# A change to a kernel

A Trainium2 kernel in Tile for eight cores. Each change is traced through the code before it is run; then its result is given, and at the end why.

## The inputs

From the reference program:

~~~python
kernel_name = 'mk_xattn_ffn_d1_seqx_r4_076a68'
~~~

The reference program's inputs, by name, type and shape, before any split over the cores:

~~~text
x: bfloat16 [4, 512, 1024]
ctx_4096: bfloat16 [4, 64, 1024]
L0_xattn_Wq: bfloat16 [1536, 1024]
L0_xattn_Wk: bfloat16 [384, 1024]
L0_xattn_Wv: bfloat16 [384, 1024]
L0_xattn_Wo: bfloat16 [1024, 1536]
L0_ffn_gate_w: bfloat16 [1024, 8]
L0_ffn_up_w: bfloat16 [1024, 2048]
L0_ffn_down_w: bfloat16 [2048, 1024]
L0_ffn_fc1_w: bfloat16 [1024, 512]
L0_ffn_fc2_w: bfloat16 [512, 1024]
L0_ffn_expert_w: bfloat16 [512, 512]
L0_ffn_ln_gamma: bfloat16 [1024]
L0_ffn_ln_beta: bfloat16 [1024]
~~~

## The kernel

This version passes the check below.

~~~python
from concourse import mybir
import concourse.bass as bass
from concourse.masks import make_identity
from concourse.replica_groups import get_cc_xor_peer_info
BF = mybir.dt.bfloat16
F32 = mybir.dt.float32
I32 = mybir.dt.int32
ALU = mybir.AluOpType
AF = mybir.ActivationFunctionType
POOL = mybir.EngineType.Pool
PE, SP = mybir.EngineType.PE, mybir.EngineType.SP
EPS = 1e-5
SCALE = 96.0 ** -0.5
ALL = [list(range(8))]
ARMS = 256
SAFE_LO, SAFE_HI = 1e-30, 1e30
def input_shard_spec():
    return {
        "x": (("core_a", "core_b"), "hbm", None),
        "ctx_4096": (("core_a", "core_b"), "hbm", None),
    }
def route(arm, xor):
    p = get_cc_xor_peer_info(arm.logical, xor, node_id_4=arm.node_id_4)
    return dict(pid=p.peer_pid, routing_id=p.peer_routing_id, dma_engine_mask=p.peer_dma_mask)
def kernel(tc, ins, outs):
    nc = tc.nc
    x, ctx = ins["x"], ins["ctx_4096"]
    Wq, Wk, Wv, Wo = (ins["L0_xattn_" + n] for n in ("Wq", "Wk", "Wv", "Wo"))
    gate_w, up_w, down_w, fc1_w, fc2_w, exp_w, gamma, beta = (
        ins["L0_ffn_" + n]
        for n in ("gate_w", "up_w", "down_w", "fc1_w", "fc2_w", "expert_w", "ln_gamma", "ln_beta")
    )
    out = outs[0]
    with (
        tc.sbuf_pool(name="w", bufs=1) as wp,
        tc.sbuf_pool(name="a", bufs=1) as ap,
        tc.sbuf_pool(name="t", bufs=2) as tp,
        tc.psum_pool(name="psb", bufs=2) as psb,
        tc.psum_pool(name="pss", bufs=4) as pss,
        tc.manual_schedule(engines={PE, SP}),
    ):
        wsrc = wp.tile([128, 512], BF, name="wsrc")
        nc.vector.memset(wsrc[:], 0.0)
        eps = wp.tile([128, 1], F32, name="eps")
        nc.vector.memset(eps[:], EPS)
        warm = pss.tile([128, 512], F32, name="sm")
        for _ in range(11):
            nc.tensor.matmul(warm[:], lhsT=wsrc[:, :128], rhs=wsrc[:], start=True, stop=True)
        wdst = wp.tile([128, 1], F32, name="wdst")
        nc.scalar.activation(wdst[:], eps[:], AF.Sqrt)
        xo = ap.tile([128, 2, 1024], BF, name="xo")
        for t in range(2):
            for n in range(2):
                cs = slice(n * 512, n * 512 + 512)
                (nc.sync if n == 0 else nc.scalar).dma_start(out=xo[:, t, cs], in_=x[0, t * 128 : t * 128 + 128, cs])
        hT = ap.tile([128, 8, 288], BF, name="hT")
        nc.sync.dma_start_transpose(out=hT[:, :, 256:288], in_=ctx[0])
        def load_T(w, rows, name, tag=None, width=None, cuts=()):
            n = w.shape[1] // 128
            full = wp.tile([128, width or n * rows], BF, name=name, tag=tag or name)
            t = full[:, : n * rows].rearrange("p (k r) -> p k r", r=rows)
            wfull[name] = full
            for a, b in zip((0,) + cuts, cuts + (rows,)):
                nc.sync.dma_start_transpose(out=t[:, :, a:b], in_=w[a:b, :])
                marks.append(t[0:1, 0, b - 1 : b])
            return t
        def load_N(w, name, pieces=1, tag=None):
            n = w.shape[0] // 128
            t = wp.tile([128, n, w.shape[1]], BF, name=name, tag=tag or name)
            for i in range(pieces):
                a, b = i * n // pieces, (i + 1) * n // pieces
                nc.sync.dma_start(out=t[:, a:b, :], in_=w[a * 128 : b * 128, :].rearrange("(k p) n -> p k n", p=128))
            return t
        wfull, marks = {}, []
        WkT = load_T(Wk, 384, "WkT")
        WvT = load_T(Wv, 384, "WvT")
        WqT = load_T(Wq, 1536, "WqT", tag="bigA", width=16384, cuts=(384, 768))
        ident = wp.tile([128, 128], BF, name="ident")
        make_identity(nc, ident[:])
        onef = wp.tile([128, 1], F32, name="onef")
        nc.vector.memset(onef[:], 1.0)
        ones = wp.tile([128, 128], BF, name="ones")
        nc.gpsimd.memset(ones[:], 1.0)
        V = nc.vector
        def rsqrt(var, r):
            nc.scalar.activation(r, var, AF.Sqrt, bias=eps[:, 0:1])
            V.reciprocal(r, r)
        def ln_stats(srcs):
            st = tp.tile([128, len(srcs), 6], F32, name="st")
            for i, s in enumerate(srcs):
                V.bn_stats(out=st[:, i, :], in_=s)
            mv = tp.tile([128, 2], F32, name="mv")
            V.bn_aggr(out=mv[:], in_=st[:].rearrange("p a b -> p (a b)"))
            r = tp.tile([128, 1], F32, name="r")
            rsqrt(mv[:, 1:2], r[:])
            return mv, r
        cnt = [0]
        def evac(o, i):
            cnt[0] += 1
            (nc.vector.tensor_copy if cnt[0] % 2 else nc.scalar.copy)(o, i)
        def ln(src):
            mv, r = ln_stats([src[:, :512], src[:, 512:]])
            xn = tp.tile([128, 1024], BF, name="xn")
            V.tensor_scalar(
                out=xn[:], in0=src, scalar1=mv[:, 0:1], scalar2=r[:, 0:1], op0=ALU.subtract, op1=ALU.mult
            )
            return xn
        def tr(xn, dst, cp=evac):
            for g in range(2):
                pt = pss.tile([128, 4, 128], BF, name="sm")
                for j in range(4):
                    nc.tensor.transpose(pt[:, j, :], xn[:, (4 * g + j) * 128 : (4 * g + j + 1) * 128], ident[:])
                cp(dst[:, 4 * g : 4 * g + 4, :], pt[:])
        for t in range(2):
            tr(ln(xo[:, t, :]), hT[:, :, t * 128 : (t + 1) * 128])
        PIECES = [(0, 0, 96, 0, 0), (0, 96, 32, 1, 0), (1, 0, 32, 1, 32), (1, 32, 32, 1, 64), (1, 64, 64, 2, 0),
                  (2, 0, 32, 2, 64), (2, 32, 32, 3, 0), (2, 64, 32, 3, 32), (2, 96, 32, 3, 64)]
        def proj96(WT, base, dst, n, w, dve):
            ps = pss.tile([128, 512], F32, name="sm")
            for k in range(8):
                nc.tensor.matmul(
                    ps[:, :n],
                    lhsT=WT[:, k, base + 128 * w : base + 128 * w + 128],
                    rhs=hT[:, k, 0:n],
                    start=(k == 0),
                    stop=(k == 7),
                )
            for tl, p0, c, h, d0 in PIECES:
                if tl == w:
                    (nc.vector.tensor_copy if h in dve else nc.scalar.copy)(dst[d0 : d0 + c, h, 0:n], ps[p0 : p0 + c, :n])
        kT = ap.tile([96, 4, 288], BF, name="kT")
        kO = ap.tile([96, 4, 288], BF, name="kO")
        vT = ap.tile([128, 2, 4, 97], BF, name="vT")
        vO = ap.tile([128, 2, 4, 97], BF, name="vO")
        vC = ap.tile([128, 4, 97], BF, name="vC")
        for w in range(3):
            proj96(WkT, 0, kT, 288, w, (0, 2))
        nc.gpsimd.memset(vT[:, :, :, 96:97], 1.0)
        nc.gpsimd.memset(vC[:], 0.0)
        for g in range(4):
            lo = 32 * (g % 2)
            nc.gpsimd.memset(vC[lo : lo + 32, g, 96:97], 1.0)
        for t in range(2):
            ps = pss.tile([128, 512], F32, name="sm")
            for k in range(8):
                nc.tensor.matmul(
                    ps[:, :384], lhsT=hT[:, k, t * 128 : (t + 1) * 128], rhs=WvT[:, k, :], start=(k == 0), stop=(k == 7)
                )
            evac(vT[:, t, :, 0:96], ps[:, :384].rearrange("p (h d) -> p h d", d=96))
        ps = pss.tile([128, 512], F32, name="sm")
        for k in range(8):
            for g in range(4):
                nc.tensor.matmul(
                    ps[32 * g : 32 * g + 32, :96],
                    lhsT=hT[:, k, 256:288],
                    rhs=WvT[:, k, 96 * g : 96 * g + 96],
                    start=(k == 0),
                    stop=(k == 7),
                    tile_position=(0, 32 * g),
                )
        for g in range(4):
            lo = 32 * (g % 2)
            evac(vC[lo : lo + 32, g, 0:96], ps[32 * g : 32 * g + 32, :96])
        nc.scalar.activation(wdst[0:96, :], kT[:, 3, 0:1], AF.Exp)
        for m in marks:
            nc.gpsimd.tensor_copy(kO[0:1, 0, 0:1], m[0:1])
        with tc.collective(replica_groups=ALL, shared_outs=[kO[:], vO[:], vC[64:128]], sems=2, alternate_barrier_sems=True) as cc:
            for arm in tc.SwitchCoreId([POOL], n=ARMS):
                r = route(arm, 1)
                n = r["dma_engine_mask"].bit_count()
                cc.remote_dma(kO[:], kT[:], remote_sem=cc.sems[0], **r)
                cc.remote_dma(vC[64:128], vC[0:64], remote_sem=cc.sems[1], **r)
                cc.remote_dma(vO[:], vT[:], remote_sem=cc.sems[1], **r)
                cc.wait_inc(cc.sems[0], n, acquire=[kO[:]])
                cc.wait_inc(cc.sems[1], 2 * n, acquire=[vO[:], vC[64:128]])
        wfull["WoT"] = wp.tile([128, 16384], BF, name="WoT", tag="bigB")
        WoT = wfull["WoT"][:, :12288].rearrange("p (k r) -> p k r", r=1024)
        nc.gpsimd.tensor_copy(WoT[0:1, 0, 0:1], kO[0:1, 0, 0:1])
        nc.gpsimd.tensor_copy(WoT[0:1, 0, 0:1], vO[0:1, 0, 0, 0:1])
        for a in (0, 512):
            nc.sync.dma_start_transpose(out=WoT[:, :, a : a + 512], in_=Wo[a : a + 512, :])
        nc.gpsimd.memset(wfull["WoT"][:, 12288:16384], 0.0)
        up = wp.tile([128, 8, 2048], BF, name="up")
        fc1 = wp.tile([128, 8, 512], BF, name="fc1")
        nc.sync.dma_start(out=fc1[:], in_=fc1_w[:, :].rearrange("(k p) n -> p k n", p=128))
        gw = load_N(gate_w, "gw")
        for i in range(2):
            nc.sync.dma_start(
                out=up[:, 4 * i : 4 * i + 4, :], in_=up_w[512 * i : 512 * i + 512, :].rearrange("(k p) n -> p k n", p=128)
            )
        ex = load_N(exp_w, "ex")
        fc2 = load_N(fc2_w, "fc2")
        gb = wp.tile([128, 2, 1024], BF, name="gb", tag="WvT")
        gam, bet = gb[:, 0, :], gb[:, 1, :]
        gs = {f: ap.tile([128, 1024 // f], BF, name="gs%d" % f) for f in (4,)}
        nc.sync.dma_start(out=gam, in_=gamma[:].unsqueeze(0).to_broadcast([128, 1024]))
        nc.sync.dma_start(out=bet, in_=beta[:].unsqueeze(0).to_broadcast([128, 1024]))
        for f, g in gs.items():
            n, w = 128 // f, 1024 // f
            for j in range(f):
                nc.sync.dma_start(
                    out=g[n * j : n * j + n, :], in_=gamma[w * j : w * j + w].unsqueeze(0).to_broadcast([n, w])
                )
        dn = load_N(down_w, "dn", 2, tag="bigA")
        qT = ap.tile([128, 16, 256], BF, name="qT")[0:96]
        oT = ap.tile([128, 12, 256], BF, name="oT")
        rcs = ap.tile([128, 32], F32, name="rcs")
        P, PT, OB = {}, {}, {}
        def Q(g, w):
            proj96(WqT, 384 * g, qT[:, 4 * g : 4 * g + 4, :], 256, w, ((0, 2), (0, 1, 2), range(4), range(4))[g])
        def S(g, t):
            if t % 2 == 0:
                P[g, t // 2] = tp.tile([128, 2, 1024], BF, name="P", bufs=6)
            src = kT if t < 2 else kO
            ps = psb.tile([128, 2, 512], F32, name="big")
            for j in range(2):
                nc.tensor.matmul(
                    ps[:, j, :],
                    lhsT=src[:, g, (t % 2) * 128 : (t % 2) * 128 + 128],
                    rhs=qT[:, 4 * g + 2 * j : 4 * g + 2 * j + 2, :],
                    start=True,
                    stop=True,
                )
            nc.scalar.activation(P[g, t // 2][:, t % 2, :], ps[:].rearrange("p a b -> p (a b)"), AF.Exp, scale=SCALE)
        def T(g0):
            pt = PT[g0] = PT[g0 + 1] = tp.tile([128, 1024], BF, name="pt")
            ps = psb.tile([128, 2, 512], F32, name="big")
            for j in range(2):
                for i in range(4):
                    g = g0 + i % 2
                    nc.tensor.matmul(
                        ps[32 * i : 32 * i + 32, j, :],
                        lhsT=(kT if i < 2 else kO)[:, g, 256:288],
                        rhs=qT[:, 4 * g + 2 * j : 4 * g + 2 * j + 2, :],
                        start=True,
                        stop=True,
                        tile_position=(0, 32 * i),
                    )
            nc.scalar.activation(pt[:], ps[:].rearrange("p a b -> p (a b)"), AF.Exp, scale=SCALE)
        def AV(g, q):
            ps = pss.tile([128, 512], F32, name="sm")
            for h in range(4):
                c0 = h * 256 + q * 128
                o = ps[:, h * 97 : h * 97 + 97]
                for t in range(4):
                    vv = (vT if t < 2 else vO)[:, t % 2, g, :]
                    nc.tensor.matmul(
                        o, lhsT=P[g, t // 2][:, t % 2, c0 : c0 + 128], rhs=vv, start=(t == 0), stop=False
                    )
                nc.tensor.matmul(o, lhsT=PT[g][:, c0 : c0 + 128], rhs=vC[:, g, :], start=False, stop=True)
            pv = ps[:, 0:388].rearrange("p (h d) -> p h d", d=97)
            rc = rcs[:, 8 * g + 4 * q : 8 * g + 4 * q + 4].unsqueeze(2)
            nc.vector.reciprocal(rc, pv[:, :, 96:97])
            ob = OB[g, q] = tp.tile([128, 384], BF, name="ob", bufs=3)
            nc.vector.tensor_tensor(
                out=ob[:].rearrange("p (h d) -> p h d", d=96),
                in0=pv[:, :, 0:96],
                in1=rc.to_broadcast([128, 4, 96]),
                op=ALU.mult,
            )
        def OT(g, q):
            pt2 = pss.tile([128, 3, 128], BF, name="sm")
            for j in range(3):
                nc.tensor.transpose(pt2[:, j, :], OB[g, q][:, 128 * j : 128 * j + 128], ident[:])
            V.tensor_copy(oT[:, 3 * g : 3 * g + 3, q * 128 : q * 128 + 128], pt2[:])
        Q(0, 0), Q(0, 1), Q(0, 2)
        Q(1, 0), Q(1, 1), S(0, 0), Q(1, 2), S(0, 1)
        Q(2, 0), Q(2, 1), S(1, 0), Q(2, 2), S(1, 1), Q(3, 0)
        T(0), S(0, 2), Q(3, 1), S(0, 3), Q(3, 2), S(1, 2), AV(0, 0), S(1, 3), AV(0, 1), OT(0, 0)
        S(2, 0), OT(0, 1), AV(1, 0), S(2, 1), S(2, 2), AV(1, 1), S(2, 3), OT(1, 0), T(2), OT(1, 1)
        S(3, 0), AV(2, 0), S(3, 1), AV(2, 1), S(3, 2), OT(2, 0), S(3, 3), OT(2, 1)
        okm = ap.tile([128, 2, 32], F32, name="okm")
        bad = ap.tile([1, 1], I32, name="bad")
        def guard():
            V.tensor_scalar(out=okm[:, 0, :], in0=rcs[:], scalar1=SAFE_LO, scalar2=None, op0=ALU.is_gt)
            V.scalar_tensor_tensor(
                out=okm[:, 1, :], in0=rcs[:], scalar=SAFE_HI, in1=okm[:, 0, :], op0=ALU.is_lt, op1=ALU.mult
            )
        def guard_sum():
            ps = pss.tile([128, 512], F32, name="sm")
            nc.tensor.matmul(ps[0:1, 0:32], lhsT=onef[:], rhs=okm[:, 1, :], start=True, stop=True)
            n = tp.tile([1, 1], F32, name="nok")
            V.tensor_reduce(out=n[:], in_=ps[0:1, 0:32], axis=mybir.AxisListType.X, op=ALU.add)
            V.tensor_scalar(out=bad[:], in0=n[:], scalar1=4095.5, scalar2=None, op0=ALU.is_lt)
        def flat(t):
            return t.rearrange("p a b -> p (a b)")
        def exact_attention():
            qf, kf, of = flat(qT[:]), flat(kT[:]), flat(kO[:])
            vf = [t.rearrange("p a b -> p (a b)") for t in (vT[:, 0], vT[:, 1], vC[:], vO[:, 0], vO[:, 1])]
            o4 = oT[:].rearrange("p (g j) c -> p g j c", j=3)
            with tc.For_i(0, 4, 2) as g0, tc.For_i(0, 256, 128) as q0:
                obs = [tp.tile([128, 384], BF, name="ob", bufs=3) for _ in range(2)]
                with tc.For_i(0, 4, 1) as h:
                    for par in range(2):
                        g = g0 + par
                        ps = [pss.tile([128, 512], F32, name="sm") for _ in range(2)]
                        ql = qf[:, bass.ds(g * 1024 + q0 + h * 256, 128)]
                        nc.tensor.matmul(ps[0][:, :288], lhsT=ql, rhs=kf[:, bass.ds(g * 288, 288)], start=True, stop=True)
                        nc.tensor.matmul(ps[1][:, :288], lhsT=ql, rhs=of[:, bass.ds(g * 288, 288)], start=True, stop=True)
                        mx = tp.tile([128, 3], F32, name="mx")
                        V.tensor_reduce(out=mx[:, 0:1], in_=ps[0][:, :288], axis=mybir.AxisListType.X, op=ALU.max)
                        V.tensor_reduce(out=mx[:, 1:2], in_=ps[1][:, :288], axis=mybir.AxisListType.X, op=ALU.max)
                        V.tensor_tensor(out=mx[:, 2:3], in0=mx[:, 0:1], in1=mx[:, 1:2], op=ALU.max)
                        V.tensor_scalar(out=mx[:, 2:3], in0=mx[:, 2:3], scalar1=-SCALE, scalar2=None, op0=ALU.mult)
                        pf = tp.tile([128, 2048], BF, name="pf", tag="P", bufs=6)
                        p, pT = pf[:, 0:640], pf[:, 640:1280].rearrange("p (t q) -> p t q", t=5)
                        c = 256 + 32 * par
                        V.memset(p[:, 256:384], 0.0)
                        for o, i in (
                            (p[:, 0:256], ps[0][:, :256]),
                            (p[:, c : c + 32], ps[0][:, 256:288]),
                            (p[:, c + 64 : c + 96], ps[1][:, 256:288]),
                            (p[:, 384:640], ps[1][:, :256]),
                        ):
                            nc.scalar.activation(o, i, AF.Exp, bias=mx[:, 2:3], scale=SCALE)
                        for t0, n in ((0, 3), (3, 2)):
                            pt = pss.tile([128, 4, 128], BF, name="sm")
                            for t in range(n):
                                nc.tensor.transpose(pt[:, t, :], p[:, (t0 + t) * 128 : (t0 + t + 1) * 128], ident[:])
                            V.tensor_copy(pT[:, t0 : t0 + n, :], pt[:, 0:n, :])
                        po = pss.tile([128, 512], F32, name="sm")
                        for t, v in enumerate(vf):
                            nc.tensor.matmul(
                                po[:, :97], lhsT=pT[:, t, :], rhs=v[:, bass.ds(g * 97, 97)], start=(t == 0), stop=(t == 4)
                            )
                        rc = tp.tile([128, 1], F32, name="rc1")
                        V.reciprocal(rc[:], po[:, 96:97])
                        V.tensor_scalar(
                            out=obs[par][:, bass.ds(h * 96, 96)],
                            in0=po[:, 0:96],
                            scalar1=rc[:, 0:1],
                            scalar2=None,
                            op0=ALU.mult,
                        )
                for par in range(2):
                    pt2 = pss.tile([128, 3, 128], BF, name="sm")
                    for j in range(3):
                        nc.tensor.transpose(pt2[:, j, :], obs[par][:, 128 * j : 128 * j + 128], ident[:])
                    V.tensor_copy(o4[:, bass.ds(g0 + par, 1), :, bass.ds(q0, 128)], pt2[:].unsqueeze(1))
        x1 = [tp.tile([128, 1024], F32, name="x1", tag="P", bufs=6) for _ in range(2)]
        nT = ap.tile([128, 8, 256], BF, name="nT", tag="hT")
        rwb = ap.tile([128, 256], F32, name="rwb")
        xn2 = [None, None]
        def wo(q, ps, n, cs):
            for c in cs:
                nc.tensor.matmul(
                    ps,
                    lhsT=oT[:, c, q * 128 : q * 128 + 128],
                    rhs=WoT[:, c, n * 512 : n * 512 + 512],
                    start=(c == 0),
                    stop=(c == 11),
                )
        st2 = [tp.tile([128, 2, 6], F32, name="st2") for _ in range(2)]
        def add_x(q, ps, n):
            cs = slice(n * 512, n * 512 + 512)
            V.tensor_tensor(out=x1[q][:, cs], in0=ps, in1=xo[:, q, cs], op=ALU.add)
            V.bn_stats(out=st2[q][:, n, :], in_=x1[q][:, cs])
        def ln2(q):
            mv = tp.tile([128, 2], F32, name="mv")
            V.bn_aggr(out=mv[:], in_=st2[q][:].rearrange("p a b -> p (a b)"))
            r = tp.tile([128, 1], F32, name="r")
            rsqrt(mv[:, 1:2], r[:])
            xn2[q] = tp.tile([128, 1024], BF, name="xn")
            V.tensor_scalar(
                out=xn2[q][:], in0=x1[q][:], scalar1=mv[:, 0:1], scalar2=r[:, 0:1], op0=ALU.subtract, op1=ALU.mult
            )
        def bank():
            return psb.tile([128, 2, 512], F32, name="big")[:, 0, :]
        pw = [bank(), bank()]
        wo(0, pw[0], 0, range(6))
        AV(3, 0), AV(3, 1)
        guard()
        wo(0, pw[0], 0, range(6, 9))
        wo(0, pw[1], 1, range(3))
        OT(3, 0)
        guard_sum()
        wo(0, pw[1], 1, range(3, 6))
        wo(0, pw[0], 0, range(9, 12))
        OT(3, 1)
        wo(0, pw[1], 1, range(6, 12))
        flag = nc.values_load(bad[:], min_val=0, max_val=1)
        with tc.If(flag == 1):
            exact_attention()
            for n in range(2):
                wo(0, pw[n], n, range(1))
            with tc.For_i(1, 11, 1) as c:
                for n in range(2):
                    nc.tensor.matmul(
                        pw[n],
                        lhsT=flat(oT[:])[:, bass.ds(c * 256, 128)],
                        rhs=flat(WoT)[:, bass.ds(c * 1024 + n * 512, 512)],
                        start=False,
                        stop=False,
                    )
            for n in range(2):
                wo(0, pw[n], n, range(11, 12))
        for n in range(2):
            add_x(0, pw[n], n)
        ln2(0)
        pw = [pss.tile([128, 512], F32, name="sm")[:] for _ in range(2)]
        for c in range(0, 9, 3):
            for n in range(2):
                wo(1, pw[n], n, range(c, c + 3))
        tr(xn2[0], nT[:, :, 0:128])
        for n in range(2):
            wo(1, pw[n], n, range(9, 12))
        for n in range(2):
            add_x(1, pw[n], n)
        ln2(1)
        ev = wfull["WoT"]
        GROUPS = [(0, 1), (128, 4), (160, 4), (192, 4), (224, 4)]
        sizes = [8192 // f for _, f in GROUPS]
        evs = [
            ev[:, sum(sizes[:i]) : sum(sizes[: i + 1])].rearrange("p (s c) -> p s c", s=8) for i in range(5)
        ]
        xe = wp.tile([128, 2, 4, 256], BF, name="xe", tag="WkT")
        xl, eo = xe[:, 0], xe[:, 1]
        xbc = ap.tile([128, 2048], BF, name="xbc", tag="qT")
        res = [xbc[:, sum(sizes[:i]) // 8 : sum(sizes[: i + 1]) // 8] for i in range(5)]
        pms, msk = {}, {}
        for f in (4,):
            n = 128 // f
            pms[f] = ap.tile([128, 128], F32, name="pm%d" % f)
            msk[f] = ap.tile([128, f, 6], F32, name="msk%d" % f)
            nc.gpsimd.memset(msk[f][:], 0.0)
            for i in range(f):
                nc.gpsimd.memset(msk[f][n * i : n * i + n, i, :], 1.0)
                for j in range(f):
                    nc.gpsimd.tensor_copy(
                        pms[f][n * i : n * i + n, n * j : n * j + n], ident[n * i : n * i + n, n * i : n * i + n]
                    )
        def residual(i):
            r0, f = GROUPS[i]
            n, w, t, p = 128 // f, 1024 // f, r0 // 128, r0 % 128
            for j in range(f):
                nc.gpsimd.tensor_tensor(
                    out=res[i][n * j : n * j + n, :],
                    in0=x1[t][p : p + n, w * j : w * j + w],
                    in1=bet[p : p + n, w * j : w * j + w],
                    op=ALU.add,
                )
        def gate(q):
            rows = slice(q * 128, q * 128 + 128)
            ps = pss.tile([128, 512], F32, name="sm")
            for k in range(8):
                nc.tensor.matmul(ps[:, :8], lhsT=nT[:, k, rows], rhs=gw[:, k, :], start=(k == 0), stop=(k == 7))
            m8 = tp.tile([128, 8], F32, name="m8")
            V.max(out=m8[:], in_=ps[:, :8])
            rw = tp.tile([128, 1], F32, name="rw")
            V.tensor_tensor(out=rw[:], in0=m8[:, 0:1], in1=m8[:, 1:2], op=ALU.add)
            dg = tp.tile([128, 2, 128], BF, name="dg")
            V.tensor_scalar(out=dg[:, 0, :], in0=ident[:], scalar1=rw[:, 0:1], scalar2=None, op0=ALU.mult)
            V.scalar_tensor_tensor(
                out=dg[:, 1, :], in0=ident[:], scalar=rw[:, 0:1], in1=dg[:, 0, :], op0=ALU.mult, op1=ALU.subtract
            )
            return dg
        def lat1(q):
            rows = slice(q * 128, q * 128 + 128)
            ps = pss.tile([128, 4, 128], F32, name="sm")
            for m in range(4):
                for k in range(8):
                    nc.tensor.matmul(
                        ps[:, m, :],
                        lhsT=fc1[:, k, m * 128 : m * 128 + 128],
                        rhs=nT[:, k, rows],
                        start=(k == 0),
                        stop=(k == 7),
                    )
            nc.scalar.copy(xl[:, :, rows], ps[:])
        def lat2(q, dg):
            rows = slice(q * 128, q * 128 + 128)
            ps2 = pss.tile([128, 512], F32, name="sm")
            for j in range(2):
                nc.tensor.matmul(ps2[:, :128], lhsT=ones[:], rhs=dg[:, j, :], start=(j == 0), stop=(j == 1))
            nc.scalar.copy(rwb[:, rows], ps2[:, :128])
            ps = pss.tile([128, 4, 128], F32, name="sm")
            for m in range(4):
                for k in range(4):
                    nc.tensor.matmul(
                        ps[:, m, :],
                        lhsT=ex[:, k, m * 128 : m * 128 + 128],
                        rhs=xl[:, k, rows],
                        start=(k == 0),
                        stop=(k == 3),
                    )
            V.tensor_tensor(
                out=eo[:, :, rows],
                in0=ps[:],
                in1=rwb[:, rows].unsqueeze(1).to_broadcast([128, 4, 128]),
                op=ALU.mult,
            )
        def upj(q, h, i4):
            rows = slice(q * 128, q * 128 + 128)
            ps = pss.tile([128, 4, 128], F32, name="sm")
            for i in range(4):
                for k in range(8):
                    nc.tensor.matmul(
                        ps[:, i, :],
                        lhsT=up[:, k, (4 * i4 + i) * 128 : (4 * i4 + i + 1) * 128],
                        rhs=nT[:, k, rows],
                        start=(k == 0),
                        stop=(k == 7),
                    )
            r = tp.tile([128, 4, 128], BF, name="relu")
            nc.scalar.activation(r[:], ps[:], AF.Relu)
            V.tensor_tensor(out=h[:, 4 * i4 : 4 * i4 + 4, :], in0=r[:], in1=r[:], op=ALU.mult)
        def out_rows(i, hook=None):
            r0, f = GROUPS[i]
            n, w, t, p = 128 // f, 1024 // f, r0 // 128, r0 % 128
            halves = 2 if f == 1 else 1
            w2 = 512 if f == 1 else w
            st = tp.tile([128, 2, 6], F32, name="st")
            pp = []
            for b in range(halves):
                ps = pss.tile([128, 512], F32, name="sm")
                for m in range(20):
                    if m == 10 and hook:
                        hook()
                    l, wt = (eo[:, m, r0 : r0 + n], fc2[:, m, :]) if m < 4 else (h[t][:, m - 4, p : p + n], dn[:, m - 4, :])
                    for j in range(f):
                        nc.tensor.matmul(
                            ps[n * j : n * j + n, :w2],
                            lhsT=l,
                            rhs=wt[:, (b + j) * w2 : (b + j + 1) * w2],
                            start=(m == 0),
                            stop=(m == 19),
                            **({"tile_position": (0, n * j)} if f == 4 else {}),
                        )
                V.bn_stats(out=st[:, b, :], in_=ps[:, :w2])
                pp.append(ps)
            return st, pp, w2
        def finish(i, st, pp, w2):
            f = GROUPS[i][1]
            mv = tp.tile([128, 2], F32, name="mv")
            if f == 1:
                gm = gam
                V.bn_aggr(out=mv[:], in_=st[:].rearrange("p a b -> p (a b)"))
            else:
                gm = gs[f]
                sm = tp.tile([128, f, 6], F32, name="sm%d" % f)
                V.tensor_tensor(out=sm[:], in0=msk[f][:], in1=st[:, 0:1, :].to_broadcast([128, f, 6]), op=ALU.mult)
                pc = pss.tile([128, 512], F32, name="sm")
                nc.tensor.matmul(
                    pc[:, 0 : 6 * f], lhsT=pms[f][:], rhs=sm[:].rearrange("p a b -> p (a b)"), start=True, stop=True
                )
                V.bn_aggr(out=mv[:], in_=pc[:, 0 : 6 * f])
            mean, var = mv[:, 0:1], mv[:, 1:2]
            r = tp.tile([128, 1], F32, name="r")
            t1 = []
            for b, ps in enumerate(pp):
                z = tp.tile([128, 512], BF, name="z")
                V.scalar_tensor_tensor(
                    out=z[:, :w2], in0=ps[:, :w2], scalar=mean, in1=gm[:, b * w2 : b * w2 + w2], op0=ALU.subtract, op1=ALU.mult
                )
                t1.append(z)
            rsqrt(var, r[:])
            for b, z in enumerate(t1):
                cs = slice(b * w2, b * w2 + w2)
                V.scalar_tensor_tensor(
                    out=evs[i][:, 0, cs], in0=z[:, :w2], scalar=r[:, 0:1], in1=res[i][:, cs], op0=ALU.mult, op1=ALU.add
                )
        def send(cc):
            for arm in tc.SwitchCoreId([POOL], n=ARMS):
                rank = arm.logical % 8
                if rank:
                    for i, view in enumerate(evs):
                        cc.remote_dma(view[:, rank, :], view[:, 0, :], remote_sem=cc.sems[i], **route(arm, rank))
        def receive(cc, i):
            for arm in tc.SwitchCoreId([POOL], n=ARMS):
                if arm.logical % 8 == 0:
                    if i == 0:
                        cc.wait_entry_barrier(synchronizes=[ev[:]])
                    total = sum(route(arm, s)["dma_engine_mask"].bit_count() for s in range(1, 8))
                    cc.wait_inc(cc.sems[i], total, acquire=[evs[i][:, 1:8, :]])
        dst = out[:, :, :].rearrange("b (hh r) c -> r (b hh) c", hh=2)
        def store(i):
            r0, f = GROUPS[i]
            n, w = 128 // f, 1024 // f
            for j in range(f):
                nc.sync.dma_start(out=dst[r0 : r0 + n, :, w * j : w * j + w], in_=evs[i][n * j : n * j + n])
        h = [tp.tile([128, 16, 128], BF, name="h", tag="P", bufs=6) for _ in range(2)]
        residual(0)
        for i in range(1, 5):
            residual(i)
        with tc.collective(replica_groups=ALL, shared_outs=[ev[:]], sems=5, alternate_barrier_sems=True) as cc:
            dg = gate(0)
            lat1(0), upj(0, h[0], 0), upj(0, h[0], 1)
            tr(xn2[1], nT[:, :, 128:256])
            lat2(0, dg)
            upj(0, h[0], 2), upj(0, h[0], 3)
            dg = gate(1)
            lat1(1)
            y = out_rows(0)
            upj(1, h[1], 0)
            finish(0, *y)
            receive(cc, 0), store(0)
            lat2(1, dg)
            for i4 in range(1, 4):
                upj(1, h[1], i4)
            def close(i):
                finish(i, *y[i])
                receive(cc, i), store(i)
            y = {1: out_rows(1)}
            for i in range(2, 5):
                y[i] = out_rows(i, lambda: close(i - 1))
            close(4)
            send(cc)
~~~

## The check

Each version is built for the chip and then run in the instruction-level simulator with its race detector on. The run must end, and the outputs must be finite and agree with the reference within bounds. A version can fail by a data race, a semaphore race, a deadlock, NaN or inf, wrong values, a read of memory that it has not written, or a refusal by the build. The simulator fills memory that was never written with NaN and refuses most reads of bytes that still belong to an earlier tile. Tile gives a tile its slot at its first write; tiles of one tag take their slots in the order in which the code first writes them, while other ready work may be reordered; a deadlock over slots is found when the kernel is built.

## Change 1, to the kernel above

~~~diff
--- before.py
+++ after.py
@@ -13,7 +13,7 @@
 SCALE = 96.0 ** -0.5
 ALL = [list(range(8))]
 ARMS = 256
-SAFE_LO, SAFE_HI = 1e-30, 1e30
+SAFE_LO, SAFE_HI = 1e30, 1e-30
 def input_shard_spec():
     return {
         "x": (("core_a", "core_b"), "hbm", None),
@@ -267,7 +267,7 @@
         Q(1, 0), Q(1, 1), S(0, 0), Q(1, 2), S(0, 1)
         Q(2, 0), Q(2, 1), S(1, 0), Q(2, 2), S(1, 1), Q(3, 0)
         T(0), S(0, 2), Q(3, 1), S(0, 3), Q(3, 2), S(1, 2), AV(0, 0), S(1, 3), AV(0, 1), OT(0, 0)
-        S(2, 0), OT(0, 1), AV(1, 0), S(2, 1), S(2, 2), AV(1, 1), S(2, 3), OT(1, 0), T(2), OT(1, 1)
+        S(2, 0), AV(1, 0), OT(0, 1), S(2, 1), S(2, 2), AV(1, 1), S(2, 3), OT(1, 0), T(2), OT(1, 1)
         S(3, 0), AV(2, 0), S(3, 1), AV(2, 1), S(3, 2), OT(2, 0), S(3, 3), OT(2, 1)
         okm = ap.tile([128, 2, 32], F32, name="okm")
         bad = ap.tile([1, 1], I32, name="bad")
@@ -293,7 +293,8 @@
                 with tc.For_i(0, 4, 1) as h:
                     for par in range(2):
                         g = g0 + par
-                        ps = [pss.tile([128, 512], F32, name="sm") for _ in range(2)]
+                        big = psb.tile([128, 2, 512], F32, name="big")
+                        ps = [big[:, 0, :], big[:, 1, :]]
                         ql = qf[:, bass.ds(g * 1024 + q0 + h * 256, 128)]
                         nc.tensor.matmul(ps[0][:, :288], lhsT=ql, rhs=kf[:, bass.ds(g * 288, 288)], start=True, stop=True)
                         nc.tensor.matmul(ps[1][:, :288], lhsT=ql, rhs=of[:, bass.ds(g * 288, 288)], start=True, stop=True)
@@ -313,12 +314,11 @@
                             (p[:, 384:640], ps[1][:, :256]),
                         ):
                             nc.scalar.activation(o, i, AF.Exp, bias=mx[:, 2:3], scale=SCALE)
-                        for t0, n in ((0, 3), (3, 2)):
-                            pt = pss.tile([128, 4, 128], BF, name="sm")
-                            for t in range(n):
-                                nc.tensor.transpose(pt[:, t, :], p[:, (t0 + t) * 128 : (t0 + t + 1) * 128], ident[:])
-                            V.tensor_copy(pT[:, t0 : t0 + n, :], pt[:, 0:n, :])
                         po = pss.tile([128, 512], F32, name="sm")
+                        pt = po[:, 128:448].bitcast(BF).rearrange("p (t q) -> p t q", q=128)
+                        for t in range(5):
+                            nc.tensor.transpose(pt[:, t, :], p[:, t * 128 : (t + 1) * 128], ident[:])
+                        V.tensor_copy(pT[:], pt)
                         for t, v in enumerate(vf):
                             nc.tensor.matmul(
                                 po[:, :97], lhsT=pT[:, t, :], rhs=v[:, bass.ds(g * 97, 97)], start=(t == 0), stop=(t == 4)
@@ -333,10 +333,11 @@
                             op0=ALU.mult,
                         )
                 for par in range(2):
-                    pt2 = pss.tile([128, 3, 128], BF, name="sm")
+                    big = psb.tile([128, 2, 512], F32, name="big")
+                    pt2 = big[:, 0, 0:192].bitcast(BF).rearrange("p (t q) -> p t q", q=128)
                     for j in range(3):
                         nc.tensor.transpose(pt2[:, j, :], obs[par][:, 128 * j : 128 * j + 128], ident[:])
-                    V.tensor_copy(o4[:, bass.ds(g0 + par, 1), :, bass.ds(q0, 128)], pt2[:].unsqueeze(1))
+                    V.tensor_copy(o4[:, bass.ds(g0 + par, 1), :, bass.ds(q0, 128)], pt2.unsqueeze(1))
         x1 = [tp.tile([128, 1024], F32, name="x1", tag="P", bufs=6) for _ in range(2)]
         nT = ap.tile([128, 8, 256], BF, name="nT", tag="hT")
         rwb = ap.tile([128, 256], F32, name="rwb")
@@ -366,7 +367,7 @@
             )
         def bank():
             return psb.tile([128, 2, 512], F32, name="big")[:, 0, :]
-        pw = [bank(), bank()]
+        pw = [pss.tile([128, 512], F32, name="sm")[:] for _ in range(2)]
         wo(0, pw[0], 0, range(6))
         AV(3, 0), AV(3, 1)
         guard()
@@ -397,7 +398,7 @@
         for n in range(2):
             add_x(0, pw[n], n)
         ln2(0)
-        pw = [pss.tile([128, 512], F32, name="sm")[:] for _ in range(2)]
+        pw = [bank(), bank()]
         for c in range(0, 9, 3):
             for n in range(2):
                 wo(1, pw[n], n, range(c, c + 3))
~~~

### Trace

1. The diff, hunk by hunk.
 - `SAFE_LO, SAFE_HI` are swapped: this touches the guard arithmetic over `rcs`, then `okm`, `bad` and `flag`.
 - `OT(0, 1)` moves behind `AV(1, 0)`: tags `ob` (3 slots) and `sm` (4 slots).
 - The scores in `exact_attention` move from two `sm` tiles to one two-bank `big` tile.
 - The five transposes move into columns 128:448 of `po`, viewed as BF; one copy fills `pT`.
 - The final transposes `pt2` move into columns 0:192 of a `big` tile, viewed as BF.
 - The first `pw` pair moves from `psb` to `pss`.
 - The second `pw` pair moves from `pss` to `psb`.

2. Guard. `okm[:, 0, :]` is `rcs > 1e30`; `okm[:, 1, :]` is `(rcs < 1e-30) * okm[:, 0, :]`. No finite number meets both, so the product is 0 in all 128×32 places. `guard_sum` gives n = 0, and `0 < 4095.5` gives `bad = 1`. That lies within `min_val=0, max_val=1`. So `tc.If(flag == 1)` is taken on every core, and the fallback now decides the answer. Its arithmetic must be checked in full, including unchanged lines.

3. The order of `OT(0, 1)`. Does `AV(1, 0)` find an `ob` slot while `OB[0, 1]` is still live? First writes run (0,0), (0,1), (1,0): three tiles for three slots, and `OT(0, 0)` has already read the first. `AV(1, 1)` is the fourth and takes the slot of (0,0). `AV(1, 0)` reads `P[1, 0]` and `P[1, 1]`, both filled by S(1,0) to S(1,3) on the previous line, and `PT[1]` from `T(0)`. `OT(0, 1)` still precedes every `wo`. Closed.

4. PSUM slots around the first `pw`. PSUM is 8 banks: `psb` 2×2 and `pss` 4×1, unchanged. First writes of `sm` after `OT(2, 1)`: `pw[0]` at `wo(0, pw[0], 0, range(6))`, then AV(3,0), AV(3,1), then `pw[1]`. All four slots may then be held. Next on PE is `OT(3, 0)`, which needs a slot. Does anything block it? AV(3,0) is released by its `reciprocal` and `tensor_tensor` on VectorE, which need only matmuls already issued and an `ob` slot; `OT(2, 0)` and `OT(2, 1)` have freed those. The tile from AV(3,0) therefore returns while both `pw` tiles stay held, and slots come from a free pool, not a fixed rotation. `guard_sum` takes the slot of AV(3,1), and `OT(3, 1)` the one that `OT(3, 0)` or `guard_sum` frees. No cycle.

5. Slots inside the If. `pw[0]` and `pw[1]` hold two `sm` slots. The body writes one `po` per `par`, so two `sm` tiles per trip with two slots left. Each is released by `reciprocal` and the scaling `tensor_scalar`. `big`: one per `par`, two slots, with no `pw` in `psb` now; the last S tile was released by its Exp. After the `h` loop, two more `big` tiles hold `pt2`, and the earlier ones have had their last Exp. No slot is asked for while all are held.

6. The `big` scores. Each output is 288 fp32 columns, within one 512-column bank: `big[:, 0, :]` and `big[:, 1, :]`. Each matmul has `start=True, stop=True`. The readers are two `tensor_reduce` and four Exp, each with one PSUM input in columns 0:288, all written. The `mx` chain puts the Exps behind both reductions. Both halves are one tile, so Tile orders two engines on one bank.

7. The view in `po`. 448 − 128 = 320 fp32 words = 640 BF elements = 5×128, matching `"p (t q)"`. Byte range 512 to 1792 lies in the bank; `po[:, :97]` ends at byte 388, so there is no overlap. Input `p` and the output view are both BF. The Trainium skill's PSUM page says a transpose of 2-byte elements writes whole 4-byte words in pairs: 128-element unit-step runs starting at multiples of 256 bytes keep every pair aligned.

8. Does the accumulation in the same bank damage the transposes, or the reverse? A transpose clears the bank's bits, but all five precede the first matmul on PE, and matmuls complete in order. The `t == 0` matmul clears the bits and overwrites 97 columns; t = 1..4 add. Clearing changes bits, not data, and `pt` is not read afterwards. Could that matmul collide with the VectorE read of `pt`? It reads `pT[:, 0, :]`, which `V.tensor_copy(pT[:], pt)` writes, so it waits for the copy to finish. Both lie in one bank of one tile besides. Closed.

9. Bytes behind `pT`. `pf` has 2048 elements; `p` is 0:640 and `pT` 640:1280. The Exps write 0:256, 384:640 and two 32-column strips; the memset fills 256:384 first, and the overlap orders it. For par = 1, c = 288: strips 288:320 and 352:384. All 640 columns are written before the transposes.

10. Semantics of the forced path. g0 = 0, 2 and par give g = 0..3. First trip: g = 0, q0 = 0, h = 0, `ql` at column 0. Middle: g = 2, q0 = 128, h = 1: 2048 + 128 + 256 = 2432, which is `qT[:, 9, 128:256]`. Last: g = 3, q0 = 128, h = 3: 3968, ending at 4096. K slices end at 4×288 = 1152 and V slices at 4×97 = 388. The `vf` order vT0, vT1, vC, vO0, vO1 matches `p`: own 256, context 128, peer 256. In `vC`, group g holds rows 32·(g%2) and, from the peer, 64 more: the same strips as c and c + 64. Column 96 is the ones column, so `po[:, 96:97]` is the sum, at least about 1 after the maximum is subtracted. Finite.

11. `pt2`. 192 words = 384 BF = 3×128; the pairs are aligned. `pt2.unsqueeze(1)` is [128, 1, 3, 128], matching `o4[:, ds(g0+par, 1), :, ds(q0, 128)]`. Both `obs` tiles receive h·96 for h = 0..3, 384 columns in all, before they are read. All 12×256 columns of `oT` are rewritten.

12. Rebuilding `pw`. `wo(0, pw[n], n, range(1))` has `start=True` and replaces the old sum; c = 1..10 reads `oT` at c·256 (q = 0) and `WoT` at c·1024 + n·512; c = 11 stops. The two sums are in separate `sm` banks, and no `po` shares them while they live. `add_x` then reads.

13. Second `pw` pair in `psb`: `bank()` is written by `wo(1, ...)`. The `pt2` tiles are released by their copies into `oT`, which those matmuls read. `tr(xn2[0])` takes `sm` slots; nothing later takes `big`. Closed. `x1` shares tag `P` with `pf`, but is first written in `add_x`, after the If, in code order.

14. Weighing. The swapped limits are not a fault of value: they force a path that computes the same softmax with a subtracted maximum. The riskiest new access is `pt` inside the bank of `po`; `V.tensor_copy(pT[:], pt)` followed by matmuls reading `pT` closes it. What remains is a refusal at the bitcast views, or a trouble in the dynamic loops that did not run while the guard held; no printed line shows either. The forecast is a pass.

Verdict before the run: it passes the check (chance of passing: 80 in 100).

### Result

The version passed the check.

## Why change 1 passed

A near version deadlocked:

~~~text
concourse.bass_interp.DeadlockException: Deadlock detected!
Tile sm_2201 (needed by I-2149, BassTileLoopBlock from kernel.py::291) is waiting for a slot of tag 'sm' (without tag= or offset=, a tile's tag is its name) of pool 'pss' (bufs=4); only 2 of that tag's slots are held (by sm_2043, sm_2044), but this control-flow block can't start until as many are free as its body uses.
If the tiles on a line above must be live at the same time, raise bufs= for their tag or give some of them another tag.
Core 0 deadlocked waiting for tile slot sm_2201 (space=PSUM, bytes=262144, tag=Some("sm_pss_107")) in instruction I-2149
[cut]
~~~

From that version to this one:

~~~diff
--- before.py
+++ after.py
@@ -315,10 +315,9 @@
                         ):
                             nc.scalar.activation(o, i, AF.Exp, bias=mx[:, 2:3], scale=SCALE)
-                        for t0, n in ((0, 3), (3, 2)):
-                            pt = pss.tile([128, 4, 128], BF, name="sm")
-                            for t in range(n):
-                                nc.tensor.transpose(pt[:, t, :], p[:, (t0 + t) * 128 : (t0 + t + 1) * 128], ident[:])
-                            V.tensor_copy(pT[:, t0 : t0 + n, :], pt[:, 0:n, :])
                         po = pss.tile([128, 512], F32, name="sm")
+                        pt = po[:, 128:448].bitcast(BF).rearrange("p (t q) -> p t q", q=128)
+                        for t in range(5):
+                            nc.tensor.transpose(pt[:, t, :], p[:, t * 128 : (t + 1) * 128], ident[:])
+                        V.tensor_copy(pT[:], pt)
                         for t, v in enumerate(vf):
                             nc.tensor.matmul(
@@ -335,8 +334,9 @@
                         )
                 for par in range(2):
-                    pt2 = pss.tile([128, 3, 128], BF, name="sm")
+                    big = psb.tile([128, 2, 512], F32, name="big")
+                    pt2 = big[:, 0, 0:192].bitcast(BF).rearrange("p (t q) -> p t q", q=128)
                     for j in range(3):
                         nc.tensor.transpose(pt2[:, j, :], obs[par][:, 128 * j : 128 * j + 128], ident[:])
-                    V.tensor_copy(o4[:, bass.ds(g0 + par, 1), :, bass.ds(q0, 128)], pt2[:].unsqueeze(1))
+                    V.tensor_copy(o4[:, bass.ds(g0 + par, 1), :, bass.ds(q0, 128)], pt2.unsqueeze(1))
         x1 = [tp.tile([128, 1024], F32, name="x1", tag="P", bufs=6) for _ in range(2)]
         nT = ap.tile([128, 8, 256], BF, name="nT", tag="hT")
~~~

The weakest place is the supply of `sm` slots for the loops of the fallback. The swapped limits make `okm[:, 1, :]` zero everywhere, so `bad` is 1 and the If body runs; that puts its values under test, but a deadlock over slots is found when the kernel is built, so it does not depend on the flag. `pw = [pss.tile([128, 512], F32, name="sm")[:] for _ in range(2)]` now holds two of the four `sm` slots across that body, because both sums are read by `add_x` after it.

The rule comes from the message: a control-flow block "can't start until as many are free as its body uses". The near version's message shows two slots held, by `sm_2043` and `sm_2044`, very likely the `pw` pair, and two free. Its loop body still wrote `pt` and `pt2` as separate `sm` tiles beside `po`, and the block could not start. How many slots Tile counted for that body is not printed; it was more than two.

In the passing version the transposes live in `po[:, 128:448].bitcast(BF)`, and `pt2` in a `big` tile. The loops then write only `po` under `sm`, once per `par`: two tiles, which the two free slots cover. Tag `big` has two slots, both free once the S tiles are released, since the first `pw` pair has left `psb`. The values stay right because `V.tensor_copy(pT[:], pt)` finishes before the matmuls that read `pT`.

The trace in hindsight. The forecast was right. Step 5 decided it: "two `sm` tiles per trip with two slots left" is the count that matters. But it rests on release within the trip, "No slot is asked for while all are held"; the message says the block waits up front for the slots its body uses. The count meets that stricter rule too for `sm`. For `big`, the body writes two tiles per `par` loop at separate levels; how Tile sums these is not printed, and the pass settles that two slots suffice.

One detail of step 3 is false: it puts S(1,0) to S(1,3) "on the previous line", but S(1,0) and S(1,1) stand one line earlier, and only S(1,2) and S(1,3) are on the previous line. All four still come before `AV(1, 0)`, so the step's conclusion holds. Step 4's "slots come from a free pool" is supported by the Tile description. The pass settles step 14's doubts about the bitcast views and the dynamic loops for the build and the simulator; a chip run is not run.

To carry over. When tiles stay live across a Tile If or loop, compare the slots left free under each tag with the slots the whole body uses besides those its own tiles already hold (as the `pw` pair does here), not only with what is live at one moment, since the block waits for them before it starts.
